# A separate step order for the second-layer stream of the last sequence, in a hand-scheduled five-engine transformer kernel

A Trainium2 kernel in raw Bass, reviewed for correctness before it was run.

## The reference

~~~python
import numpy as np
import jax
import jax.numpy as jnp
def _softmax(x, axis=-1):
    return jax.nn.softmax(x, axis=axis)
def _gelu(x):
    return jax.nn.gelu(x, approximate=True)
def _silu(x):
    return jax.nn.silu(x)
def _sigmoid(x):
    return jax.nn.sigmoid(x)
def _layernorm(x, axis=-1, eps=1e-05):
    m = jnp.mean(x, axis=axis, keepdims=True)
    v = jnp.var(x, axis=axis, keepdims=True)
    return (x - m) / jnp.sqrt(v + eps)
def _scatter_add(tgt, idx, src, axis=0):
    return tgt.at[idx].add(src)
def _segment_sum(src, seg, n):
    return jax.ops.segment_sum(src, seg, n)
kernel_name = 'mk_xattn_ffn_d2_seqx_r8_d4b351'
def setup_inputs(seed: int=0):
    np.random.seed(seed)
    _w = jnp.asarray
    def _rec_inputs():
        import jax
        import jax.numpy as jnp
        _rk = jax.random.key(seed)
        x = -0.0002928 + 1 * jax.random.normal(jax.random.fold_in(_rk, 1), (8, 256, 128), jnp.float32)
        _lenS = 256 - jax.random.randint(jax.random.fold_in(_rk, 7), (8,), 0, max(1, 256 // 4) + 1, jnp.int32)
        _lenS2 = 256 - jax.random.randint(jax.random.fold_in(_rk, 8), (8,), 0, max(1, 256 // 4) + 1, jnp.int32)
        _ctx_512P = jax.random.normal(jax.random.fold_in(_rk, 11), (8, 16, 64), jnp.float32)
        _ctx_512c = jax.random.dirichlet(jax.random.fold_in(_rk, 511), 0.3 * jnp.ones((16,), jnp.float32), (8, 256))
        _ctx_512t = jnp.einsum('bsk,bkd->bsd', _ctx_512c, _ctx_512P)
        _ctx_512t = _ctx_512t * jax.lax.rsqrt(jnp.mean(jnp.square(_ctx_512t)) + 1e-12) * 0.953939
        ctx_512 = 0.00222621 + 0.99962 * (_ctx_512t + 0.3 * jax.random.normal(jax.random.fold_in(_rk, 611), (8, 256, 64), jnp.float32))
        return (x, ctx_512)
    x, ctx_512 = _rec_inputs()
    def _L0_xattn_setup():
        import jax, jax.numpy as jnp
        import numpy as np
        B, T, TC, C, CC, H = (2, 256, 64, 128, 64, 16)
        D = C // H
        def _heads(t):
            b, l, _ = t.shape
            return t.reshape(b, l, H, D).transpose(0, 2, 1, 3)
        key = jax.random.key(seed)
        ks = jax.random.split(key, 18)
        w = lambda k, i, o: jax.random.normal(k, (i, o), jnp.float32) / np.sqrt(i).astype(np.float32)
        return {'x': jax.random.normal(ks[0], (B, T, C), jnp.float32), 'cross_input': jax.random.normal(ks[1], (B, TC, CC), jnp.float32), 'Wk': w(ks[2], C, C), 'bk': jnp.zeros((C,), jnp.float32), 'Wq': w(ks[3], C, C), 'bq': jnp.zeros((C,), jnp.float32), 'Wv': w(ks[4], C, C), 'bv': jnp.zeros((C,), jnp.float32), 'Wck': w(ks[5], CC, C), 'bck': jnp.zeros((C,), jnp.float32), 'Wcq': w(ks[6], C, C), 'bcq': jnp.zeros((C,), jnp.float32), 'Wcv': w(ks[7], CC, C), 'bcv': jnp.zeros((C,), jnp.float32), 'Wp': w(ks[8], C, C), 'bp': jnp.zeros((C,), jnp.float32)}
    _L0_xattn_all = _L0_xattn_setup()
    _L0_xattn_in = {k: v for k, v in _L0_xattn_all.items() if k in ('Wk', 'bk', 'Wq', 'bq', 'Wv', 'bv', 'Wck', 'bck', 'Wcq', 'bcq', 'Wcv', 'bcv', 'Wp', 'bp')}
    del _L0_xattn_all
    def _L0_ffn_setup():
        import jax, jax.numpy as jnp
        import numpy as np
        N_EMBD = 128
        NUM_EXPERTS = 8
        TOP_K = 2
        D_FF = 4 * N_EMBD
        B, S = (4, 256)
        key = jax.random.key(seed)
        ks = jax.random.split(key, 7)
        scale = lambda fan_in: 1.0 / np.sqrt(fan_in)
        x = jax.random.normal(ks[0], (B, S, N_EMBD), dtype=jnp.float32)
        W_router = jax.random.normal(ks[1], (N_EMBD, NUM_EXPERTS), dtype=jnp.float32) * scale(N_EMBD)
        b_router = jnp.zeros((NUM_EXPERTS,), dtype=jnp.float32)
        W1 = jax.random.normal(ks[2], (NUM_EXPERTS, N_EMBD, D_FF), dtype=jnp.float32) * scale(N_EMBD)
        b1 = jnp.zeros((NUM_EXPERTS, D_FF), dtype=jnp.float32)
        W2 = jax.random.normal(ks[3], (NUM_EXPERTS, D_FF, N_EMBD), dtype=jnp.float32) * scale(D_FF)
        b2 = jnpp = jnp.zeros((NUM_EXPERTS, N_EMBD), dtype=jnp.float32)
        return {'x': x, 'W_router': W_router, 'b_router': b_router, 'W1': W1, 'b1': b1, 'W2': W2, 'b2': b2}
    _L0_ffn_all = _L0_ffn_setup()
    _L0_ffn_in = {k: v for k, v in _L0_ffn_all.items() if k in ('W_router', 'b_router', 'W1', 'b1', 'W2', 'b2')}
    del _L0_ffn_all
    def _L1_xattn_setup():
        import jax, jax.numpy as jnp
        import numpy as np
        B, LQ, LK = (8, 256, 256)
        QD, KD, VD = (128, 64, 64)
        key = jax.random.key(seed)
        ks = jax.random.split(key, 9)
        s = 0.02
        return {'query': jax.random.normal(ks[0], (B, LQ, QD), jnp.float32), 'key': jax.random.normal(ks[1], (B, LK, KD), jnp.float32), 'value': jax.random.normal(ks[2], (B, LK, VD), jnp.float32), 'Wq': jax.random.normal(ks[3], (QD, QD), jnp.float32) * s, 'bq': jnp.zeros((QD,), jnp.float32), 'Wk': jax.random.normal(ks[4], (KD, QD), jnp.float32) * s, 'bk': jnp.zeros((QD,), jnp.float32), 'Wv': jax.random.normal(ks[5], (VD, QD), jnp.float32) * s, 'bv': jnp.zeros((QD,), jnp.float32)}
    _L1_xattn_all = _L1_xattn_setup()
    _L1_xattn_in = {k: v for k, v in _L1_xattn_all.items() if k in ('Wq', 'bq', 'Wk', 'bk', 'Wv', 'bv')}
    del _L1_xattn_all
    def _L1_ffn_setup():
        import jax, jax.numpy as jnp
        import numpy as np
        B, T, DIM = (2, 256, 128)
        H, DH, E, K = (16, 64, 8, 2)
        key = jax.random.key(seed)
        ks = jax.random.split(key, 7)
        s = 0.02
        return {'x': jax.random.normal(ks[0], (B, T, DIM), jnp.float32), 'Wq': jax.random.normal(ks[1], (H, DH, DIM), jnp.float32) * s, 'Wk': jax.random.normal(ks[2], (H, DH, DIM), jnp.float32) * s, 'Wv': jax.random.normal(ks[3], (E, DH, DIM), jnp.float32) * s, 'Ws': jax.random.normal(ks[4], (H, E, DIM), jnp.float32) * s, 'Wd': jax.random.normal(ks[5], (H, E, DIM), jnp.float32) * s, 'Wo': jax.random.normal(ks[6], (E, DIM, DH), jnp.float32) * s}
    _L1_ffn_all = _L1_ffn_setup()
    _L1_ffn_in = {k: v for k, v in _L1_ffn_all.items() if k in ('Wq', 'Wk', 'Wv', 'Ws', 'Wd', 'Wo')}
    del _L1_ffn_all
    return {'x': x, 'ctx_512': ctx_512, 'L0_xattn_Wk': _L0_xattn_in['Wk'], 'L0_xattn_bk': _L0_xattn_in['bk'], 'L0_xattn_Wq': _L0_xattn_in['Wq'], 'L0_xattn_bq': _L0_xattn_in['bq'], 'L0_xattn_Wv': _L0_xattn_in['Wv'], 'L0_xattn_bv': _L0_xattn_in['bv'], 'L0_xattn_Wck': _L0_xattn_in['Wck'], 'L0_xattn_bck': _L0_xattn_in['bck'], 'L0_xattn_Wcq': _L0_xattn_in['Wcq'], 'L0_xattn_bcq': _L0_xattn_in['bcq'], 'L0_xattn_Wcv': _L0_xattn_in['Wcv'], 'L0_xattn_bcv': _L0_xattn_in['bcv'], 'L0_xattn_Wp': _L0_xattn_in['Wp'], 'L0_xattn_bp': _L0_xattn_in['bp'], 'L0_ffn_W_router': _L0_ffn_in['W_router'], 'L0_ffn_b_router': _L0_ffn_in['b_router'], 'L0_ffn_W1': _L0_ffn_in['W1'], 'L0_ffn_b1': _L0_ffn_in['b1'], 'L0_ffn_W2': _L0_ffn_in['W2'], 'L0_ffn_b2': _L0_ffn_in['b2'], 'L1_xattn_Wq': _L1_xattn_in['Wq'], 'L1_xattn_bq': _L1_xattn_in['bq'], 'L1_xattn_Wk': _L1_xattn_in['Wk'], 'L1_xattn_bk': _L1_xattn_in['bk'], 'L1_xattn_Wv': _L1_xattn_in['Wv'], 'L1_xattn_bv': _L1_xattn_in['bv'], 'L1_ffn_Wq': _L1_ffn_in['Wq'], 'L1_ffn_Wk': _L1_ffn_in['Wk'], 'L1_ffn_Wv': _L1_ffn_in['Wv'], 'L1_ffn_Ws': _L1_ffn_in['Ws'], 'L1_ffn_Wd': _L1_ffn_in['Wd'], 'L1_ffn_Wo': _L1_ffn_in['Wo']}
def reference(x, ctx_512, L0_xattn_Wk, L0_xattn_bk, L0_xattn_Wq, L0_xattn_bq, L0_xattn_Wv, L0_xattn_bv, L0_xattn_Wck, L0_xattn_bck, L0_xattn_Wcq, L0_xattn_bcq, L0_xattn_Wcv, L0_xattn_bcv, L0_xattn_Wp, L0_xattn_bp, L0_ffn_W_router, L0_ffn_b_router, L0_ffn_W1, L0_ffn_b1, L0_ffn_W2, L0_ffn_b2, L1_xattn_Wq, L1_xattn_bq, L1_xattn_Wk, L1_xattn_bk, L1_xattn_Wv, L1_xattn_bv, L1_ffn_Wq, L1_ffn_Wk, L1_ffn_Wv, L1_ffn_Ws, L1_ffn_Wd, L1_ffn_Wo):
    import jax
    import jax.numpy as jnp
    def _L0_xattn_ref(x, cross_input, Wk, bk, Wq, bq, Wv, bv, Wck, bck, Wcq, bcq, Wcv, bcv, Wp, bp):
        import jax, jax.numpy as jnp
        import numpy as np
        B, T, TC, C, CC, H = (2, 256, 64, 128, 64, 16)
        D = C // H
        def _heads(t):
            b, l, _ = t.shape
            return t.reshape(b, l, H, D).transpose(0, 2, 1, 3)
        scale = np.float32(1.0 / np.sqrt(D))
        q = _heads(x @ Wq + bq)
        k = _heads(x @ Wk + bk)
        v = _heads(x @ Wv + bv)
        att = jnp.einsum('bhqd,bhkd->bhqk', q, k) * scale
        causal = jnp.tril(jnp.ones((T, T), bool))
        att = jnp.where(causal[None, None], att, -jnp.inf)
        y = jnp.einsum('bhqk,bhkd->bhqd', jax.nn.softmax(att, axis=-1), v)
        qc = _heads(x @ Wcq + bcq)
        kc = _heads(cross_input @ Wck + bck)
        vc = _heads(cross_input @ Wcv + bcv)
        attc = jnp.einsum('bhqd,bhkd->bhqk', qc, kc) * scale
        y = y + jnp.einsum('bhqk,bhkd->bhqd', jax.nn.softmax(attc, axis=-1), vc)
        y = y.transpose(0, 2, 1, 3).reshape(x.shape[0], T, C)
        return y @ Wp + bp
    def _L0_ffn_ref(x, W_router, b_router, W1, b1, W2, b2):
        import jax, jax.numpy as jnp
        import numpy as np
        N_EMBD = 128
        NUM_EXPERTS = 8
        TOP_K = 2
        D_FF = 4 * N_EMBD
        B, S = (4, 256)
        Bv, Sv, D = x.shape
        flat_x = x.reshape(-1, D)
        T = flat_x.shape[0]
        logits = flat_x @ W_router + b_router
        top_vals, top_idx = jax.lax.top_k(logits, TOP_K)
        neg_inf = jnp.full_like(logits, -jnp.inf)
        sparse_logits = neg_inf.at[jnp.arange(T)[:, None], top_idx].set(top_vals)
        router_weights = jax.nn.softmax(sparse_logits, axis=-1)
        final_output = jnp.zeros_like(flat_x)
        for e in range(NUM_EXPERTS):
            expert_mask = jnp.any(top_idx == e, axis=-1)
            h = jax.nn.relu(flat_x @ W1[e] + b1[e])
            y = h @ W2[e] + b2[e]
            w = router_weights[:, e] * expert_mask.astype(x.dtype)
            final_output = final_output + y * w[:, None]
        return final_output.reshape(Bv, Sv, D)
    def _L1_xattn_ref(query, key, value, Wq, bq, Wk, bk, Wv, bv):
        import jax, jax.numpy as jnp
        import numpy as np
        B, LQ, LK = (8, 256, 256)
        QD, KD, VD = (128, 64, 64)
        q = jnp.einsum('bld,de->ble', query, Wq) + bq
        k = jnp.einsum('bld,de->ble', key, Wk) + bk
        v = jnp.einsum('bld,de->ble', value, Wv) + bv
        scores = jnp.einsum('bqe,bke->bqk', q, k)
        attn = jax.nn.softmax(scores, axis=-1)
        out = jnp.einsum('bqk,bke->bqe', attn, v)
        return out
    def _L1_ffn_ref(x, Wq, Wk, Wv, Ws, Wd, Wo):
        import jax, jax.numpy as jnp
        import numpy as np
        B, T, DIM = (2, 256, 128)
        H, DH, E, K = (16, 64, 8, 2)
        scale = DH ** (-0.5)
        q = jnp.einsum('btc,hdc->bhtd', x, Wq)
        k = jnp.einsum('btc,hdc->bhtd', x, Wk)
        gate_v = jnp.einsum('btc,hec->bthe', x, Ws)
        w, sel = jax.lax.top_k(gate_v, K)
        wsig = jax.nn.sigmoid(w)
        oh = jax.nn.one_hot(sel, E, dtype=x.dtype)
        mix_v = jnp.einsum('bthk,bthke->bthe', wsig, oh)
        proj_v = jnp.einsum('btc,edc->bted', x, Wv)
        v = jnp.einsum('bthe,bted->bhtd', mix_v, proj_v)
        scores = jnp.einsum('bhid,bhjd->bhij', q * scale, k)
        probs = jax.nn.softmax(scores, axis=-1)
        attn = jnp.einsum('bhij,bhjd->bihd', probs, v)
        gate_o = jnp.einsum('btc,hec->bthe', x, Wd)
        _, sel_o = jax.lax.top_k(gate_o, K)
        mask_o = jax.nn.one_hot(sel_o, E, dtype=x.dtype).sum(axis=3)
        res = jnp.einsum('bthe,bthd,efd->bthf', mask_o, attn, Wo)
        return res.sum(axis=2)
    x = x + _L0_xattn_ref(_layernorm(x, axis=-1), ctx_512, L0_xattn_Wk, L0_xattn_bk, L0_xattn_Wq, L0_xattn_bq, L0_xattn_Wv, L0_xattn_bv, L0_xattn_Wck, L0_xattn_bck, L0_xattn_Wcq, L0_xattn_bcq, L0_xattn_Wcv, L0_xattn_bcv, L0_xattn_Wp, L0_xattn_bp)
    x = x + _L0_ffn_ref(_layernorm(x, axis=-1), L0_ffn_W_router, L0_ffn_b_router, L0_ffn_W1, L0_ffn_b1, L0_ffn_W2, L0_ffn_b2)
    x = x + _L1_xattn_ref(_layernorm(x, axis=-1), ctx_512, ctx_512, L1_xattn_Wq, L1_xattn_bq, L1_xattn_Wk, L1_xattn_bk, L1_xattn_Wv, L1_xattn_bv)
    x = x + _L1_ffn_ref(_layernorm(x, axis=-1), L1_ffn_Wq, L1_ffn_Wk, L1_ffn_Wv, L1_ffn_Ws, L1_ffn_Wd, L1_ffn_Wo)
    return x
_drawn_inputs = setup_inputs
def setup_inputs(seed=0):
    import zlib
    import numpy as np
    out = dict(_drawn_inputs(seed))
    spreads = {'L0_xattn_bk': (0.0, 0.8),
     'L0_xattn_bq': (0.0, 0.1),
     'L0_xattn_bv': (0.0, 0.1),
     'L0_xattn_bck': (0.0, 0.8),
     'L0_xattn_bcq': (0.0, 0.1),
     'L0_xattn_bcv': (0.0, 0.1),
     'L0_xattn_bp': (0.0, 0.1),
     'L0_ffn_b_router': (0.0, 0.1),
     'L0_ffn_b1': (0.0, 0.1),
     'L0_ffn_b2': (0.0, 0.1),
     'L1_xattn_bq': (0.0, 0.8),
     'L1_xattn_bk': (0.0, 0.8),
     'L1_xattn_bv': (0.0, 0.1)}
    factors = {'L1_xattn_Wq': 4.923,
     'L1_xattn_Wk': 4.907,
     'L1_ffn_Wq': 8.0,
     'L1_ffn_Wk': 8.0,
     'L1_ffn_Ws': 2.914}
    for name, (base, spread) in spreads.items():
        noise = np.random.default_rng([zlib.crc32(name.encode()), seed]).standard_normal(out[name].shape)
        drawn = base * np.exp(spread * noise) if base else spread * noise
        out[name] = jnp.asarray(drawn.astype(out[name].dtype))
    for name, factor in factors.items():
        out[name] = (out[name] * factor).astype(out[name].dtype)
    return out
~~~

## The kernel before

This version passed the check below.

Parts that the change does not touch are left out, as marked.

~~~python
from contextlib import ExitStack
import concourse.bass as bass
from concourse import mybir
F32 = mybir.dt.float32
F32R = mybir.dt.float32r
BF16 = mybir.dt.bfloat16
I32 = mybir.dt.int32
ALU = mybir.AluOpType
ACT = mybir.ActivationFunctionType
AX = mybir.AxisListType.X
P = 128
MASKED = -1.0e30
EPS = 1.0e-5
RSQRT_MAGIC = 0x5F3759DF
ROOT_SCALE, ROOT_LINEAR, ROOT_CONST = 0.612523505, -2.043154394, 1.876295593
SELF, CROSS = 0, 1
Q0, K0, QC, KC = range(4)
def transformer_program(nc, a, out):
    B, T, C = a["x"].shape
    CC = a["ctx_512"].shape[2]
    H = 16
    D = C // H
    NT = T // P
    G = H // 4
    E = a["L0_ffn_W_router"].shape[1]
    F = a["L0_ffn_W1"].shape[2]
    FC = F // P
    HB, DH, _ = a["L1_ffn_Wq"].shape
    PR = HB // 2
# ... lines 30 to 33 left out
    with ctx:
        def sb(name, shape, dt=F32):
            return ctx.enter_context(nc.sbuf_tensor(name, shape, dt))
        def sem(name):
            return ctx.enter_context(nc.semaphore(name))
        banks = [ctx.enter_context(nc.psum_tensor(f"bank{i}", [P, 512], F32)) for i in range(8)]
        BA, BB = banks[:4], banks[4:]
# ... lines 41 to 80 left out
        DV = D + 1
        va = sb("va", [P, 2, NT, H * DV + 32 - DV])
        negmax = sb("negmax", [P, 3 * D + P + 32])
        NPA = 9
# ... lines 85 to 115 left out
        NPB = 8
# ... lines 117 to 130 left out
        def dram(name, shape):
            return nc.dram_tensor(name, shape, F32, kind="Internal").ap()
# ... lines 133 to 172 left out
        PER_SEQ = dict(
# ... lines 174 to 182 left out
        S = {n: sem(n) for n in names}
        first_sem = min(s.num for s in S.values())
        assert max(s.num for s in S.values()) - first_sem == len(names) - 1
        seq_sems = range(first_sem, first_sem + len(names))
        biases = (a["L0_xattn_bq"], a["L0_xattn_bk"], a["L0_xattn_bcq"], a["L0_xattn_bck"])
        stack_loads_sp = [(raw0[:, Q0, :], a["L0_xattn_Wq"]), (raw0[:, K0, :], a["L0_xattn_Wk"])]
        stack_loads_sp += [(braw[4 * kind:4 * kind + 4, :], b.rearrange("(g n) -> g n", n=32)) for kind, b in enumerate(biases)]
        stack_loads_act = [(raw0[:, QC, :], a["L0_xattn_Wcq"]), (raw0[0:CC, KC, :], a["L0_xattn_Wck"])]
        row_loads = [
            (brow[0:1, 0, :], a["L0_xattn_bv"].unsqueeze(0)), (brow[0:1, 1, :], a["L0_xattn_bcv"].unsqueeze(0)),
            (brow[0:1, 2, :], a["L0_xattn_bp"].unsqueeze(0)), (brow[0:1, 3, :], a["L1_xattn_bv"].unsqueeze(0)),
            (brow[0:1, 4, 0:E], a["L0_ffn_b_router"].unsqueeze(0)),
            (wp0[:, :], a["L0_xattn_Wp"]), (wv0[:, :], a["L0_xattn_Wv"]), (wcv0[:, :], a["L0_xattn_Wcv"]),
            (b1_rows, a["L0_ffn_b1"].rearrange("e (c n) -> (e c) n", n=P)),
            (bqk_rows[0:1, :], a["L1_xattn_bq"].unsqueeze(0)), (bqk_rows[1:2, :], a["L1_xattn_bk"].unsqueeze(0)),
        ]
        last_loads = [
            (rawqk[:, 0], a["L1_ffn_Wq"].rearrange("h d c -> (h d) c").rearrange("(r p) c -> p r c", p=P)),
            (rawqk[:, 1], a["L1_ffn_Wk"].rearrange("h d c -> (h d) c").rearrange("(r p) c -> p r c", p=P)),
            (rawv, a["L1_ffn_Wv"].rearrange("e d c -> (e d) c").rearrange("(r p) c -> p r c", p=P)),
            (rawg[:, 0, :], a["L1_ffn_Ws"].rearrange("h e c -> (h e) c")),
            (rawg[:, 1, :], a["L1_ffn_Wd"].rearrange("h e c -> (h e) c")),
            (w_router[:, :], a["L0_ffn_W_router"]), (b2[:, :], a["L0_ffn_b2"]),
            (wq1[:, :], a["L1_xattn_Wq"]), (wk1[:, :], a["L1_xattn_Wk"]), (wv1[:, :], a["L1_xattn_Wv"]),
            (rawo[:, :, 0, :], a["L1_ffn_Wo"].rearrange("e f d -> f e d")),
            (rawo[:, :, 1, :], a["L1_ffn_Wo"].rearrange("e f d -> f e d")),
        ]
        expert_loads = [
            (w1[:, :, :], a["L0_ffn_W1"].rearrange("e c f -> c e f")),
            (w2[:, :, :, :], a["L0_ffn_W2"].rearrange("e (k p) n -> p e k n", p=P)),
        ]
        N_CONST = 4 + E + 3
        N_ZERO = 3
        N_SPREAD = 4 * 3
        turned_to = [wqk_t[:, k, 4 * i:4 * i + 4, :].rearrange("p r n -> p (r n)") for k in range(2) for i in range(2)]
        turned_to += [wv_t[:, :], wgate_t[:, :, :].rearrange("p k n -> p (k n)")]
        turned_to += [wo_t[:, 4 * i:4 * i + 4, :].rearrange("p r n -> p (r n)") for i in range(2)]
        turned_from = [[rawqk[:, k, 4 * i + r, :] for r in range(4)] for k in range(2) for i in range(2)]
        turned_from += [[rawv[:, r, :] for r in range(4)], [rawg[:, r, :] for r in range(2)],
                        [rawo[:, r, :, :].rearrange("p s d -> p (s d)") for r in range(4)],
                        [rawo[:, 4 + r, :, :].rearrange("p s d -> p (s d)") for r in range(4)]]
        N_TURN = len(turned_to)
        def norm_stats(link, inp, s):
            n = ln[s]
            for t in range(NT):
                link(nc.vector.bn_stats(n["stat"][:, t, :], inp[:, t, :]), wait=(t == NT - 1))
            for t in range(NT):
                link(nc.vector.bn_aggr(n["mv"][:, t, :], n["stat"][:, t, :]), wait=(t == NT - 1))
            link(nc.vector.tensor_scalar(n["ve"][:, :], n["mv"][:, :, 1], EPS, None, ALU.add))
            link(nc.vector.tensor_scalar(n["rstd"][:, :].bitcast(I32), n["ve"][:, :].bitcast(I32), -0.5, float(RSQRT_MAGIC),
                                         ALU.mult, ALU.add))
        def norm_root(link, s):
            n = ln[s]
            ve, sq, half, rstd = n["ve"], n["sq"], n["half"], n["rstd"]
            link(nc.vector.tensor_tensor(sq[:, :], rstd[:, :], rstd[:, :], ALU.mult))
            link(nc.vector.scalar_tensor_tensor(half[:, :], sq[:, :], ROOT_SCALE, ve[:, :], ALU.mult, ALU.mult))
            link(nc.vector.scalar_tensor_tensor(sq[:, :], half[:, :], ROOT_LINEAR, half[:, :], ALU.add, ALU.mult))
            link(nc.vector.scalar_tensor_tensor(rstd[:, :], sq[:, :], ROOT_CONST, rstd[:, :], ALU.add, ALU.mult))
            link(nc.vector.tensor_tensor(sq[:, :], rstd[:, :], rstd[:, :], ALU.mult))
            link(nc.vector.scalar_tensor_tensor(half[:, :], sq[:, :], -0.5, ve[:, :], ALU.mult, ALU.mult))
            link(nc.vector.scalar_tensor_tensor(rstd[:, :], half[:, :], 1.5, rstd[:, :], ALU.add, ALU.mult))
        def norm_apply(inp, s, done):
            n = ln[s]
            for t in range(NT):
                ins = nc.vector.tensor_scalar(n["xn"][:, t, :], inp[:, t, :], n["mv"][:, t, 0:1], n["rstd"][:, t:t + 1],
                                              ALU.subtract, ALU.mult)
            ins.then_inc(done, 1)
        def top2_vector(link, vals, n, bufs, parts=(0, 1)):
            f1, f2, ta, tb = [b[:, 0:n * E].rearrange("p (n e) -> p n e", e=E) for b in bufs[:4]]
            v, m = vals.rearrange("p (n e) -> p n e", e=E), bufs[4][:, 0:n]
            def wide(s):
                return s.unsqueeze(2).broadcast_to([P, n, E])
            ranks = rank[:, :].unsqueeze(1).broadcast_to([P, n, E])
            for f, src in ((f1, v), (f2, ta)):
                if (f is f1 and 0 in parts) or (f is f2 and 1 in parts):
                    link(nc.vector.tensor_reduce(m, src, AX, ALU.max))
                    link(nc.vector.tensor_tensor(tb, src, wide(m), ALU.is_ge))
                    link(nc.vector.tensor_tensor(tb, tb, ranks, ALU.mult))
                    link(nc.vector.tensor_reduce(m, tb, AX, ALU.max))
                    link(nc.vector.tensor_tensor(f, tb, wide(m), ALU.is_equal))
                    if f is f1:
                        link(nc.vector.scalar_tensor_tensor(ta, f, MASKED, v, ALU.mult, ALU.add))
            if 1 in parts:
                link(nc.vector.tensor_tensor(f1, f1, f2, ALU.add))
        MAXS = [(CROSS, qt, j, gp) for qt in range(NT) for gp in range(2) for j in range(4)]
        MAXS += [(SELF, 0, j, None) for j in range(4)]
        MAXS += [(SELF, 1, j, gp) for gp in range(2) for j in range(4)]
        NS = len(MAXS)
        NBLK = NS // 4
        PER_J = 7
        assert NS == 4 * PER_J == 28
        KINDS = (Q0, K0, QC, KC)
        E_TURN, E_BIAS = 3, 6
        HEADS_OUT = [(0, CROSS), (1, CROSS), (0, SELF), (1, SELF), (2, CROSS), (3, CROSS), (2, SELF), (3, SELF)]
        OUT_AT = {4: 0, 5: 1, 7: 2, 8: 3, 11: 4, 12: 5}
        def tile_at(pair, k, i):
            return (2 * (PER_J * pair + k) + i) % NPA
        def heads_out_of(e):
            pair, k, i = e // (2 * PER_J), e // 2 % PER_J, e % 2
            return 4 * pair + i + (0 if k < 4 else 2)
        x_tiles = a["x"].rearrange("b (t p) c -> p (b t) c", p=P)
        ctx_tiles = a["ctx_512"].rearrange("b (t p) c -> p (b t) c", p=P)
        out_tiles = out.rearrange("b (t p) c -> p (b t) c", p=P)
        def run(name, first, end):
            return [(name, i) for i in range(first, end)]
        STEPS_A = [("a_values", 0), *run("a_max", 0, 7), ("a_shift", 0), *run("a_score", 0, 14), ("f_load", 0),
                   ("a_lastpv", 0), ("a_heads", 0), ("a_project", 0), ("c_kv", 0), ("a_norm2", 0),
                   ("a_norm2_apply", 0), ("a_router", 0), *run("a_expert", 0, 5), ("f_norm", 0),
                   ("a_expert", 5), ("a_expert", 6), ("f_norm_apply", 0), ("a_expert", 7), ("a_last", 0),
                   ("c_norm", 0), ("f_stack", 0), ("c_norm_apply", 0), ("f_stack", 1), ("c_q", 0), ("f_stack", 2),
                   ("c_max", 0), ("f_stack", 3), ("c_turn", 0), ("f_stack", 4), ("f_stack", 5), ("c_out", 0),
                   ("f_stack", 6), ("f_stack", 7)]
        STEPS_B = [("b_norm", 0), ("b_norm_apply", 0), ("b_gates", 0), ("b_split", 0), ("b_top2", 0),
                   *run("b_split", 1, 5), ("b_top2", 1), *run("b_split", 5, 8), ("b_top2", 2), *run("b_max", 0, 4), ("b_fill", 0), *run("b_max", 4, 8),
                   ("b_shift", 0), ("b_score", 0), ("b_mix", 0), ("b_score", 1), ("b_mix", 1),
                   ("b_score", 2), ("b_score", 3), ("b_attend", 0), ("b_score", 4), ("b_score", 5),
                   ("b_attend", 1), ("b_score", 6), ("b_score", 7), ("b_attend", 2), ("b_attend", 3),
                   ("b_weigh", 0), ("b_gather", 0), ("b_gather", 1), ("b_out", 0)]
        AFTER_A = (60, 62, 63, 64, 65, 65, 65, 67, 67, 67, 67, 69, 71, 72, 72, 72, 75, 76, 76, 76, 77, 80, 81, 82, 82, 85, 86, 86, 86, 90, 98, 99, 105, 105, 106, 112, 113, 114, 114, 117, 117, 117)
        assert len(AFTER_A) == len(STEPS_B)
        LAST_B, LAST_AFTER = STEPS_B, AFTER_A
        def stream_b(q):
            return (LAST_B, LAST_AFTER) if q == B - 1 else (STEPS_B, AFTER_A)
        def maxima_before(q, half):
            steps = stream_b(q)[0]
            place = steps.index(("b_mix", half))
            count = sum(name == "b_max" for name, _ in steps[:place])
            assert count < 8 or steps.index(("b_shift", 0)) < place
            return count
        def merged():
            timed = []
            for q in range(B):
                for k, (name, i) in enumerate(STEPS_A):
                    timed.append((q * len(STEPS_A) + k, 0, name, i, q + 1 if name[0] == "f" else q))
                for k, (name, i) in enumerate(stream_b(q)[0]):
                    timed.append((q * len(STEPS_A) + stream_b(q)[1][k], k + 1, name, i, q))
            once_after = {("a_max", n): ("s_turn", n) for n in range(NBLK)}
            once_after[("a_shift", 0)] = ("s_turn", NBLK)
            order = [("f_load", 0, 0), ("s_first", 0, 0), ("f_norm", 0, 0), ("f_norm_apply", 0, 0), ("s_cols", 0, 0)]
            order += [("f_stack", u, 0) for u in range(4)] + [("s_rows", 0, 0)]
            order += [("f_stack", u, 0) for u in range(4, 8)] + [("s_bias", 0, 0)]
            for _, _, name, i, q in sorted(timed, key=lambda step: step[:2]):
                if q < B:
                    order.append((name, i, q))
                if q == 0 and (name, i) in once_after:
                    order.append(once_after[(name, i)] + (0,))
            return order
        def sequences(steps):
            now = [0]
            def upto(name, n):
                return PER_SEQ[name] * now[0] + n
            with nc.Block(no_gpsimd_drain=True) as block:
                @block.sync
                def _(sp):
                    def f_load(_):
                        q = now[0]
                        if q > 0:
                            sp.wait_ge(S["f_xt"], upto("f_xt", 0))
                        sp.dma_start(cx_f[:, :, :], ctx_tiles[:, q * NT:(q + 1) * NT, :]).then_inc(S["f_in"], 16)
                        if q > 0:
                            sp.wait_ge(S["a_x1"], upto("a_x1", 0))
                        sp.dma_start(x_f[:, :, :], x_tiles[:, q * NT:(q + 1) * NT, :]).then_inc(S["f_in"], 16)
                    def s_first(_):
                        for dst, src in stack_loads_sp:
                            sp.dma_start(dst, src).then_inc(s_w_stack, 16)
                        for dst, src in row_loads:
                            sp.dma_start(dst, src).then_inc(s_w_rows, 16)
                        for dst, src in last_loads:
                            sp.dma_start(dst, src).then_inc(s_w_last, 16)
                    def b_gates(_):
                        sp.wait_ge(S["b_pvc"], upto("b_pvc", 2))
                        sp.dma_start(pv_d.rearrange("t p e d -> p t (e d)"), pvs[:, :, :]).then_inc(S["b_pd"], 16)
                    def b_split(u):
                        if u != 2:
                            return
                        sp.wait_ge(S["b_pd"], upto("b_pd", 16))
                        for t in range(NT):
                            sp.dma_start(pvr[64 * t:64 * t + 64, :, :],
                                         pv_d[t].rearrange("(g s) e d -> (s e) g d", s=T8)).then_inc(S["b_pr"], 16)
                    def b_top2(i):
                        if i != 2:
                            return
                        sp.wait_ge(S["b_mw"], upto("b_mw", 1))
                        sp.dma_start(mix_d.rearrange("t g s e h -> (g s) t (e h)"), mix[:, :, :]).then_inc(S["b_md"], 16)
                        sp.dma_start(sel_d.rearrange("(t g) s h e -> (g s) t (h e)", t=NT),
                                     top_b[0][:, :].rearrange("p (k t n) -> p k t n", k=2, t=NT)[:, 1]).then_inc(S["b_md"], 16)
                    def b_fill(_):
                        sp.wait_ge(S["b_md"], upto("b_md", 32))
                        sp.wait_ge(S["b_bz"], upto("b_bz", 1))
                        for t in range(NT):
                            for i in range(T8):
                                sp.dma_start(bd_v[64 * t + 8 * i:64 * t + 8 * i + 8, :, i, :],
                                             mix_d[t, :, i].rearrange("g e h -> e g h")).then_inc(S["b_dm"], 16)
                    def b_mix(half):
                        if half != 1:
                            return
                        for t in range(NT):
                            sp.wait_ge(S["b_ve"], upto("b_ve", 3 + t))
                            sp.dma_start(v_d[t].rearrange("g s h d -> (s h) g d"), vb[:, t, :, 0:DH]).then_inc(S["b_vd"], 16)
                        sp.wait_ge(S["b_bz"], upto("b_bz", 2))
                        for i in range(T8):
                            sp.dma_start(bd_o[HB * i:HB * i + HB, :, i, :],
                                         sel_d[:, i].rearrange("n h e -> h n e")).then_inc(S["b_do"], 16)
                        sp.wait_ge(S["b_vd"], upto("b_vd", 32))
                        for t in range(NT):
                            sp.dma_start(vb[:, t, :, 0:DH], v_d[t].rearrange("g s h d -> (g s) h d")).then_inc(S["b_vr"], 16)
                    def b_attend(hg):
                        sp.wait_ge(S["b_at"], upto("b_at", 2 * hg + 2))
                        sp.dma_start(at_d.rearrange("t g s h d -> (g s) t h d")[:, :, 4 * hg:4 * hg + 4, :],
                                     at[:, :, 4 * hg:4 * hg + 4, :]).then_inc(S["b_ad"], 16)
                    def b_weigh(_):
                        sp.wait_ge(S["b_ad"], upto("b_ad", 64))
                        for half in range(2):
                            for t in range(NT):
                                n = TG * t + 8 * half
                                sp.dma_start(atr[:, n:n + 8, :],
                                             at_d[t, 8 * half:8 * half + 8].rearrange("g s h d -> (s h) g d"))\
                                    .then_inc(S["b_ar1" if half else "b_ar0"], 16)
                    def b_out(_):
                        sp.wait_ge(S["b_xo"], upto("b_xo", NT))
                        sp.dma_start(out_tiles[:, now[0] * NT:(now[0] + 1) * NT, :], x_b[:, :, :]).then_inc(S["a_out"], 16)
                        if now[0] == B - 1:
                            sp.wait_ge(S["a_out"], upto("a_out", 16))
                    own = dict(f_load=f_load, s_first=s_first, b_gates=b_gates, b_split=b_split, b_top2=b_top2, b_fill=b_fill, b_mix=b_mix,
                               b_attend=b_attend, b_weigh=b_weigh, b_out=b_out)
                    for name, i, q in steps:
                        if name in own:
                            now[0] = q
                            own[name](i)
                @block.tensor
                def _(pe):
                    def turn_tokens(bank, src, done):
                        for t in range(NT):
                            mm = pe.transpose(bank[:, t * P:(t + 1) * P], src[:, t, :], ident[:, :])
                        mm.then_inc(done, 1)
                    def add_mask(dst, mask, n):
                        return pe.matmul(dst, ident_b[:, :], mask[:, :].unsqueeze(1).broadcast_to([P, n, P]),
                                         start=False, stop=True, skip_group_check=True)
                    def s_first(_):
                        pe.wait_ge(s_const, N_CONST)
                        pe.wait_ge(s_lo, 3)
# ... lines 424 to 431 left out
                    def s_rows(_):
                        pe.wait_ge(s_w_rows, 16 * len(row_loads))
                        for i in range(2):
                            pe.matmul(BB[1][:, 3:4], brow[0:1, i, :], ones[0:1, 0:1], start=(i == 0), stop=(i == 1))
# ... lines 436 to 444 left out
                    def s_turn(n):
                        if n == 0:
                            pe.wait_ge(s_w_last, 16 * len(last_loads))
                            pe.wait_ge(s_biased, 3)
                        if n >= 4:
# ... lines 450 to 670 left out
                    def c_out(_):
# ... lines 672 to 676 left out
                        mm.then_inc(S["c_o1"], 1)
                    def b_norm_apply(_):
                        if now[0] == 0:
                            pe.wait_ge(s_turnc, N_TURN)
                        pe.wait_ge(S["b_xn"], upto("b_xn", 1))
                        turn_tokens(BB[2], xn_b, S["b_xt"])
                    def b_gates(_):
                        pe.wait_ge(S["b_xc"], upto("b_xc", 1))
                        for t in range(NT):
# ... lines 686 to 688 left out
                        for t in range(NT):
                            pe.matmul(BB[t][:, :], xnT_b[:, t * P:(t + 1) * P], wv_t[:, :], start=True, stop=True)\
                              .then_inc(S["b_pvj"], 1)
                    def b_split(u):
                        if u == 1:
                            pe.wait_ge(S["b_gc"], upto("b_gc", 1))
# ... lines 695 to 701 left out
                        mm.then_inc(S["b_qkp"], 1)
                    def b_max(m):
                        qt, pp = m // 4, m % 4
                        if m == 0:
# ... lines 706 to 711 left out
                        for c in range(2):
                            for j in range(2):
# ... lines 714 to 717 left out
                                if c == 1:
                                    mm.then_inc(S["b_s"], 1)
                    def b_shift(_):
                        pe.wait_ge(S["b_mx"], upto("b_mx", 16))
                        for half in range(2):
                            if 6 <= maxima_before(now[0], half) < 8:
                                pe.wait_ge(S["b_ve"], upto("b_ve", NT * half + NT))
                        turn_tokens(BB[2], negc, S["b_ct"])
                    def b_score(pr):
                        halves = [slice(64 * i, 64 * i + 64) for i in range(2)]
                        if pr == 0:
# ... lines 729 to 737 left out
                        for i in range(2):
                            c = 64 * i + 2 * pr + i
                            pe.matmul(BB[i][:, :].rearrange("p (k q) -> p k q", k=NT),
                                      ident_r[halves[i], c:c + 1].broadcast_to([64, P]),
                                      cT[halves[i], :].unsqueeze(1).broadcast_to([64, NT, T]), start=False, stop=True,
                                      skip_group_check=True).then_inc(S["b_st"], 1)
                    def b_mix(half):
                        if half == 0:
                            pe.wait_ge(S["b_dm"], upto("b_dm", 16 * NT * T8))
# ... lines 747 to 756 left out
                        for i in range(T8):
                            g = T8 * half + i
                            for t in range(NT):
# ... lines 760 to 762 left out
                                if i == T8 - 1:
                                    mm.then_inc(S["b_mm"], 1)
                    def b_attend(hg):
                        pe.wait_ge(S["b_ex"], upto("b_ex", 4 * hg + 4))
                        if hg == 0:
                            pe.wait_ge(S["b_vr"], upto("b_vr", 16 * NT))
                            pe.wait_ge(S["b_ve"], upto("b_ve", 2 * NT))
                        for qt in range(NT):
# ... lines 771 to 778 left out
                            mm.then_inc(S["b_pv"], 1)
                    def b_gather(half):
                        if half == 0:
                            pe.wait_ge(S["b_ex"], upto("b_ex", HB))
# ... lines 783 to 789 left out
                        mm.then_inc(S["b_z"], 1)
                    def b_out(_):
                        pe.wait_ge(S["b_zc"], upto("b_zc", 2))
                        pe.wait_ge(S["b_at"], upto("b_at", 8))
# ... lines 794 to 800 left out
                    own = dict(s_first=s_first, s_cols=s_cols, s_rows=s_rows, s_bias=s_bias, s_turn=s_turn,
                               f_norm_apply=f_norm_apply, f_stack=f_stack, a_values=a_values, a_max=a_max, a_shift=a_shift,
                               a_score=a_score, a_lastpv=a_lastpv, a_heads=a_heads, a_project=a_project, a_norm2_apply=a_norm2_apply,
                               a_router=a_router, a_expert=a_expert, c_kv=c_kv, c_norm_apply=c_norm_apply, c_q=c_q,
                               c_max=c_max, c_turn=c_turn, c_out=c_out, b_norm_apply=b_norm_apply,
                               b_gates=b_gates, b_split=b_split, b_max=b_max, b_shift=b_shift, b_score=b_score,
                               b_mix=b_mix, b_attend=b_attend, b_gather=b_gather, b_out=b_out)
                    for name, i, q in steps:
                        if name in own:
# ... lines 810 to 812 left out
                def _(act):
                    def s_first(_):
                        for dst, src in stack_loads_act:
                            act.dma_start(dst, src).then_inc(s_w_stack, 16)
                        act.wait_ge(s_zero, N_ZERO)
                        act.wait_ge(s_w_stack, 16 * (len(stack_loads_sp) + len(stack_loads_act)))
                        for kind in range(4):
                            rows = CC if kind == KC else P
# ... lines 821 to 829 left out
                    def s_turn(n):
                        act.wait_ge(s_turned, n + 1)
                        width = P * len(turned_from[n])
                        nc.scalar.copy(turned_to[n], BB[n % 4][:, 0:width]).then_inc(s_turnc, 1)
                    def f_norm_apply(_):
# ... lines 835 to 898 left out
                    def c_turn(_):
                        act.wait_ge(S["c_pt"], upto("c_pt", 1))
                        nc.scalar.copy(p1T[:, :, :].rearrange("p t n -> p (t n)"), BA[1][:, :]).then_inc(S["c_pc"], 1)
                    def b_norm_apply(_):
                        act.wait_ge(S["b_xt"], upto("b_xt", 1))
                        nc.scalar.copy(xnT_b[:, :], BB[2][:, 0:T]).then_inc(S["b_xc"], 1)
                    def b_gates(_):
                        for t in range(NT):
                            act.wait_ge(S["b_pvj"], upto("b_pvj", t + 1))
                            nc.scalar.copy(pvs[:, t, :], BB[t][:, :]).then_inc(S["b_pvc"], 1)
                        act.wait_ge(S["b_gc"], upto("b_gc", 1))
                        nc.scalar.activation(eg[:, :, :], gates[:, 0, :, :], ACT.Exp, scale=-1.0).then_inc(S["b_sg"], 1)
                    def b_split(u):
                        act.wait_ge(S["b_qkp"], upto("b_qkp", u + 1))
                        r = 2 * (u % 4)
                        nc.scalar.copy(qk_hi[:, u // 4, r:r + 2, :].rearrange("p r n -> p (r n)"),
                                       BB[(u + 2) % 4][:, :]).then_inc(S["b_hi"], 1)
                    def b_score(pr):
                        for h in (2 * pr, 2 * pr + 1):
                            act.wait_ge(S["b_st"], upto("b_st", h + 1))
                            if h >= NPB:
                                act.wait_ge(S["b_pv"], upto("b_pv", 2 * ((h - NPB) // 4 + 1)))
                            nc.scalar.activation(pb[:, h % NPB, :], BB[h % 2][:, :], ACT.Exp, scale=SC1).then_inc(S["b_ex"], 1)
                    def b_mix(half):
                        for t in range(NT):
                            act.wait_ge(S["b_mm"], upto("b_mm", NT * half + t + 1))
                            nc.scalar.copy(vb[:, t, 8 * half:8 * half + 8, 0:DH],
                                           BB[2 + t][:, :].rearrange("p (g d) -> p g d", d=DH)).then_inc(S["b_ve"], 1)
                    def b_gather(half):
                        act.wait_ge(S["b_z"], upto("b_z", half + 1))
                        nc.scalar.copy(zT[:, :, 64 * half:64 * half + 64].rearrange("p e (g s) -> p g s e", s=T8),
                                       BB[half][:, :].rearrange("p (g s e) -> p g s e", s=T8, e=E)).then_inc(S["b_zc"], 1)
                    own = dict(s_first=s_first, s_cols=s_cols, s_turn=s_turn,
                               f_norm_apply=f_norm_apply, f_stack=f_stack, a_values=a_values, a_score=a_score, a_project=a_project,
                               a_norm2_apply=a_norm2_apply, a_router=a_router, a_expert=a_expert, c_kv=c_kv, c_norm_apply=c_norm_apply, c_q=c_q,
                               c_max=c_max, c_turn=c_turn, b_norm_apply=b_norm_apply, b_gates=b_gates,
                               b_split=b_split, b_score=b_score, b_mix=b_mix, b_gather=b_gather)
                    for name, i, q in steps:
                        if name in own:
# ... lines 938 to 940 left out
                def _(pool):
                    def s_first(_):
# ... lines 943 to 957 left out
                        nc.gpsimd.memset(va[:, :, :, 0:H * DV].rearrange("p s t (h d) -> p s t h d", d=DV)[:, :, :, :, D:DV],
                                         1.0).then_inc(s_const, 1)
                    def b_gates(_):
                        if now[0] == 0:
                            pool.wait_ge(s_spread, N_SPREAD)
                        if now[0] > 0:
                            pool.wait_ge(S["b_z"], upto("b_z", 0))
                        nc.gpsimd.memset(bd[:, :], 0.0).then_inc(S["b_bz"], 1)
                    def b_mix(half):
                        if half == 1:
                            pool.wait_ge(S["b_mm"], upto("b_mm", 2 * NT))
                            nc.gpsimd.memset(bd[:, :], 0.0).then_inc(S["b_bz"], 1)
                    def a_score(n):
# ... lines 971 to 974 left out
                        for e in (2 * n, 2 * n + 1):
                            pool.wait_ge(S["a_ex"], upto("a_ex", e + 1))
                            own_keys = pa[:, e % NPA, :].rearrange("p (g q) -> p g q", g=blocks)[:, :, 0:P]
                            nc.gpsimd.affine_select(out=own_keys, in_=own_keys, compare_op=ALU.is_ge, fill=0.0, base=0,
                                                    pattern=[[0, blocks], [1, P]], channel_multiplier=-1).then_inc(S["a_sl"], 1)
                    own = dict(s_first=s_first, b_gates=b_gates, b_mix=b_mix, a_score=a_score)
                    for name, i, q in steps:
                        if name in own:
# ... lines 983 to 985 left out
                def _(dve):
# ... lines 987 to 1004 left out
                    def s_cols(_):
                        dve.wait_ge(s_w_stack, 16 * (len(stack_loads_sp) + len(stack_loads_act)))
                        for r in range(3):
                            nc.vector.tensor_copy(bspread.rearrange("p (j r) -> p j r", r=32)[:, :, r * D:(r + 1) * D],
# ... lines 1009 to 1152 left out
                    def c_out(_):
# ... lines 1154 to 1161 left out
                        ins.then_inc(S["c_x"], 1)
                    def b_norm(_):
                        dve.wait_ge(S["c_x"], upto("c_x", 1))
                        norm_stats(link, x_mid, "b")
                        norm_root(link, "b")
                    def b_norm_apply(_):
                        norm_apply(x_mid, "b", S["b_xn"])
                        if now[0] > 0:
                            dve.wait_ge(S["a_out"], upto("a_out", 0))
                        nc.vector.tensor_copy(x_b[:, :, :], x_mid[:, :, :]).then_inc(S["b_x1"], 1)
                    def b_gates(_):
                        dve.wait_ge(S["b_g"], upto("b_g", 1))
                        nc.vector.tensor_copy(gates[:, :, :, :].rearrange("p k t n -> p t k n"),
                                              BB[3][:, :].rearrange("p (t k n) -> p t k n", t=NT, k=2)).then_inc(S["b_gc"], 1)
                    def b_split(u):
                        r = 2 * (u % 4)
                        lo = qk_lo[:, u // 4, r:r + 2, :].rearrange("p r n -> p (r n)")
                        hi = qk_hi[:, u // 4, r:r + 2, :].rearrange("p r n -> p (r n)")
                        dve.wait_ge(S["b_hi"], upto("b_hi", u + 1))
                        nc.vector.tensor_tensor(lo, BB[(u + 2) % 4][:, :], hi.bitcast(F32), ALU.subtract).then_inc(S["b_lo"], 1)
                    def b_max(m):
                        qt, pp = m // 4, m % 4
                        for j in range(2):
# ... lines 1185 to 1187 left out
                            nc.vector.tensor_reduce(negc[:, qt, c:c + 3:2], BB[(n + 2) % 4][:, :].rearrange("p (h k) -> p h k", h=2),
                                                    AX, ALU.max, negate=True).then_inc(S["b_mx"], 1)
                    def b_shift(_):
                        dve.wait_ge(S["b_ct"], upto("b_ct", 1))
                        nc.vector.tensor_copy(cT[:, :], BB[2][:, 0:T]).then_inc(S["b_cc"], 1)
                    chosen = top_b[0][:, :].rearrange("p (k t n) -> p k t n", k=2, t=NT)
                    def b_top2(i):
                        if i < 2:
                            dve.wait_ge(S["b_gc"], upto("b_gc", 1))
# ... lines 1197 to 1201 left out
                        nc.vector.tensor_tensor(mix[:, :, :].rearrange("p t (e h) -> p t h e", e=E),
                                                eg[:, :, :].rearrange("p t (h e) -> p t h e", e=E),
                                                chosen[:, 0].rearrange("p t (h e) -> p t h e", e=E), ALU.mult).then_inc(S["b_mw"], 1)
                    def b_attend(hg):
                        for qt in range(NT):
                            heads = BB[2 + qt][:, 0:4 * (DH + 1)].rearrange("p (h d) -> p h d", d=DH + 1)
# ... lines 1208 to 1210 left out
                            nc.vector.tensor_tensor(at[:, qt, 4 * hg:4 * hg + 4, :], heads[:, :, 0:DH],
                                                    rec.unsqueeze(2).broadcast_to([P, 4, DH]), ALU.mult).then_inc(S["b_at"], 1)
                    def b_out(_):
                        for t in range(NT):
                            dve.wait_ge(S["b_ro"], upto("b_ro", t + 1))
# ... lines 1216 to 1218 left out
                    own = dict(s_first=s_first, s_cols=s_cols, s_rows=s_rows, s_bias=s_bias,
                               f_norm=f_norm, f_norm_apply=f_norm_apply, f_stack=f_stack, a_values=a_values, a_max=a_max, a_shift=a_shift, a_score=a_score,
                               a_lastpv=a_lastpv, a_heads=a_heads, a_project=a_project, a_norm2=a_norm2, a_norm2_apply=a_norm2_apply, a_router=a_router,
                               a_expert=a_expert, a_last=a_last, c_norm=c_norm, c_norm_apply=c_norm_apply, c_max=c_max, c_out=c_out,
                               b_norm=b_norm, b_norm_apply=b_norm_apply, b_gates=b_gates, b_split=b_split, b_max=b_max, b_shift=b_shift,
                               b_top2=b_top2, b_attend=b_attend, b_out=b_out)
                    for name, i, q in steps:
                        if name in own:
# ... lines 1227 to 1230 left out
_INS = ['x', 'ctx_512', 'L0_xattn_Wk', 'L0_xattn_bk', 'L0_xattn_Wq', 'L0_xattn_bq', 'L0_xattn_Wv', 'L0_xattn_bv',
# ... lines 1232 to 1235 left out
def kernel(**inputs):
# ... lines 1237 to 1242 left out
    for name in _INS:
        v = _np.ascontiguousarray(inputs[name])
        arrays[f"in_{name}_dram"] = v
        aps[name] = nc.dram_tensor(f"in_{name}_dram", v.shape, _mybir.dt.from_np(v.dtype), kind="ExternalInput").ap()
    out = nc.dram_tensor("out_0_dram", inputs["x"].shape, _mybir.dt.float32, kind="ExternalOutput").ap()
# ... lines 1248 to 1251 left out
~~~

## The change

Each sequence's stream-B steps are normally interleaved with the next sequence's stream-A steps. The last sequence has no successor to overlap with, so it gets its own order, `LAST_B`. That order brings the top-2 gating and the mix-matrix fill forward, so their DRAM round trips run under the splits and the first score maxima. All its steps are placed at position 60 through `LAST_AFTER`, just past the end of its own stream A.

~~~diff
--- before.py
+++ after.py
@@ -299,9 +299,14 @@
                    ("b_attend", 1), ("b_score", 6), ("b_score", 7), ("b_attend", 2), ("b_attend", 3),
                    ("b_weigh", 0), ("b_gather", 0), ("b_gather", 1), ("b_out", 0)]
         AFTER_A = (60, 62, 63, 64, 65, 65, 65, 67, 67, 67, 67, 69, 71, 72, 72, 72, 75, 76, 76, 76, 77, 80, 81, 82, 82, 85, 86, 86, 86, 90, 98, 99, 105, 105, 106, 112, 113, 114, 114, 117, 117, 117)
         assert len(AFTER_A) == len(STEPS_B)
-        LAST_B, LAST_AFTER = STEPS_B, AFTER_A
+        LAST_B = [("b_norm", 0), ("b_norm_apply", 0), ("b_gates", 0), *run("b_split", 0, 2), *run("b_top2", 0, 3), ("b_fill", 0),
+                  *run("b_split", 2, 8), ("b_max", 0), ("b_max", 1), ("b_mix", 0), ("b_mix", 1), *run("b_max", 2, 8),
+                  ("b_shift", 0), *run("b_score", 0, 4), ("b_attend", 0), ("b_score", 4), ("b_score", 5),
+                  ("b_attend", 1), ("b_score", 6), ("b_score", 7), ("b_attend", 2), ("b_attend", 3),
+                  ("b_weigh", 0), ("b_gather", 0), ("b_gather", 1), ("b_out", 0)]
+        LAST_AFTER = [60] * len(LAST_B)
         def stream_b(q):
             return (LAST_B, LAST_AFTER) if q == B - 1 else (STEPS_B, AFTER_A)
         def maxima_before(q, half):
             steps = stream_b(q)[0]
~~~

## The check

The check is the build for the chip, then a run in the instruction-level simulator with its race detector on. The run must end, and the outputs must be finite and agree with the reference within bounds. The ways it can end:

A. it passes
B. a data race: two accesses to the same memory (SBUF, PSUM or DRAM) that nothing orders, a PSUM bank conflict among them
C. a semaphore race: a wait that different increments can meet, or an increment or clear that is not ordered with a wait and can change what the wait sees
D. deadlock or hang: instructions wait on each other for ever, whether the build finds the cycle, the simulator stops, or the run times out
E. NaN or inf turns up in an output or on the way
F. wrong values: finite, but they differ from the reference by more than the check allows
G. a read of memory that was never written or still holds another tile's data, or an access out of bounds
H. the build refuses the kernel: no space, an operand or instruction that the hardware rules do not allow, or a check of the builder such as low-precision accumulation
I. the chip stops the program with an error

## The review, before the run

**Where the steps land in the merged order (least trusted).** `merged()` sorts by `(q * len(STEPS_A) + after, k + 1)`.

- `STEPS_A` has 56 entries: `a_values` is 0, `a_score` 9–22, `f_load` 23, `a_expert` 31–35, 37, 38 and 40, `c_out` 53, and the last `f_stack` 55.
- `AFTER_A` has 42 entries, and its last three, all 117, belong to `("b_gather", 0), ("b_gather", 1), ("b_out", 0)`.
- With B = 8, those three steps of sequence 6 sit at 6·56 + 117 = 453.
- Every step of `LAST_B` sits at 7·56 + 60 = 452.

So the whole stream B of sequence 7 is emitted before the gather and output of sequence 6. Before the change only `b_norm` had offset 60. The next step had 62, so it came after the previous sequence's tail at 61. `b_norm` only writes the norm scratch from `x_mid`, so that overlap was harmless.

**Consequence on Vector.** In `b_norm_apply` of sequence 7 the engine executes `dve.wait_ge(S["a_out"], upto("a_out", 0))`, with now = 7.

- The final wait `upto("a_out", 16)` and the single DMA per sequence imply 16 per sequence, so this wait is for 112.
- In the code shown, only `b_out` on Sync increments `a_out`. Sequences 0–5 give 96.
- The missing 16 come from `b_out` of sequence 6. On Sync it stands after all of sequence 7's steps, and it waits on `b_xo`.
- That `b_xo` comes from Vector's `b_out` of sequence 6, which stands behind the blocked wait in Vector's own queue.

Vector therefore waits for itself.

**A second, independent cycle.** Pool's `b_gates` waits for `b_z >= upto("b_z", 0)`, which is 14 at two per sequence.

- Sequences 0–5 give 12. The other two come from PE's `b_gather` of sequence 6, now after PE's steps of sequence 7.
- PE's `b_mix(0)` waits on `b_dm`, which needs Sync's `b_fill`.
- `b_fill` waits on `b_bz` from that Pool memset.

**How the rest stops.** `b_xn` is incremented before Vector's wait, so PE still transposes, computes the gates and issues both `pvs` matmuls. Scalar copies `pvs`, then waits for `b_gc`. PE stops no later than `b_split(1)` on `b_gc`. Sync stores `pvs`, then waits for `b_mw` in `b_top2(2)`. No engine can advance.

**Could a race be reported first?**
- BB[2] and BB[3]: Vector's `b_attend(3)` reads of sequence 6 precede `b_xn` of sequence 7 in Vector order, and PE waits on `b_xn`.
- BB[0] and BB[1]: PE's `b_attend(3)` of sequence 6 waited for `b_ex` = 16, so the exponentials have read them.
- BB[2] before `b_split(0)`: PE waits for `b_xc`.
- `x_b` and `bd` are exactly what the two blocked waits protect, so neither is overwritten.
- `atr` is loaded by `b_weigh` of sequence 6, and no later load of it is reached.

**The internal order of `LAST_B`, taken alone.**
- `maxima_before` gives 2 for both halves, so its assertion passes and the `6 <= ... < 8` branch in `b_shift` is skipped.
- `b_split(2)` on Sync now follows `b_fill`, so `pvr` loads later. It still precedes `b_mix`.
- `b_top2(0..2)` needs only `b_gc` and `eg`.
- The bank waits inside `b_mix` and `b_max` are not visible, so some doubt remains there. They are not reached.

**Other checks.** Shapes, dtypes, allocations and arithmetic are unchanged. `LAST_AFTER` matches `LAST_B` in length. An offset of at least 62 would have put the tail of sequence 6 first.

Chances: A 2%, B 2%, C 1%, D 93%, E 0.5%, F 0.5%, G 0.5%, H 0.5%, I 0%.

Forecast: D.

## The result

The version deadlocked.

~~~text
DeadlockException: Deadlock detected!
simulate(): machine quiescent with 64 timeline(s) still parked — deadlock:
  core 0 I-10140: parked on SemWait { wait: SyncWait { sync_type: semaphore, id: 199, ant_name: Some("b_z"), wait_mode: sem_ge_imm, wait_value: Some(14), wait_reg: None }, receive_overhead_ns: 35 }
  core 0 I-10142: parked on DeviceAcquire { device: Engine { engine: Pool, component: WAIT_STAGE }, role: OTHER, parts: DeviceParts { mask: 65535, mode: 0 } }
  core 0 I-13595: parked on SemWait { wait: SyncWait { sync_type: semaphore, id: 203, ant_name: Some("a_out"), wait_mode: sem_ge_imm, wait_value: Some(112), wait_reg: None }, receive_overhead_ns: 7 }
  core 0 I-13597: parked on DeviceAcquire { device: Engine { engine: DVE, component: WAIT_STAGE }, role: OTHER, parts: DeviceParts { mask: 65535, mode: 0 } }
  core 0 I-13599: parked on DeviceAcquire { device: Engine { engine: DVE, component: WAIT_STAGE }, role: OTHER, parts: DeviceParts { mask: 65535, mode: 0 } }
  core 0 I-13601: parked on DeviceAcquire { device: Engine { engine: DVE, component: WAIT_STAGE }, role: OTHER, parts: DeviceParts { mask: 65535, mode: 0 } }
  core 0 I-13603: parked on DeviceAcquire { device: Engine { engine: DVE, component: WAIT_STAGE }, role: OTHER, parts: DeviceParts { mask: 65535, mode: 0 } }
  core 0 I-13605: parked on DeviceAcquire { device: Engine { engine: DVE, component: WAIT_STAGE }, role: OTHER, parts: DeviceParts { mask: 65535, mode: 0 } }
  core 0 I-13607: parked on DeviceAcquire { device: Engine { engine: DVE, component: WAIT_STAGE }, role: OTHER, parts: DeviceParts { mask: 65535, mode: 0 } }
  core 0 I-13609: parked on DeviceAcquire { device: Engine { engine: DVE, component: WAIT_STAGE }, role: OTHER, parts: DeviceParts { mask: 65535, mode: 0 } }
  core 0 I-13611: parked on DeviceAcquire { device: Engine { engine: DVE, component: WAIT_STAGE }, role: OTHER, parts: DeviceParts { mask: 65535, mode: 0 } }
  core 0 I-13725: parked on DeviceAcquire { device: Engine { engine: Pool, component: WAIT_STAGE }, role: OTHER, parts: DeviceParts { mask: 65535, mode: 0 } }
  core 0 I-511: parked on SemWait { wait: SyncWait { sync_type: semaphore, id: 183, ant_name: Some("b_mw"), wait_mode: sem_ge_imm, wait_value: Some(8), wait_reg: None }, receive_overhead_ns: 0 }
  core 0 I-7280: parked on DeviceAcquire { device: Engine { engine: PE, component: WAIT_STAGE }, role: OTHER, parts: DeviceParts { mask: 65535, mode: 0 } }
[cut]
~~~

## The repair

A later version passed the same check. Against the failing version:

~~~diff
--- before.py
+++ after.py
@@ -299,19 +299,19 @@
                    ("b_attend", 1), ("b_score", 6), ("b_score", 7), ("b_attend", 2), ("b_attend", 3),
                    ("b_weigh", 0), ("b_gather", 0), ("b_gather", 1), ("b_out", 0)]
         AFTER_A = (60, 62, 63, 64, 65, 65, 65, 67, 67, 67, 67, 69, 71, 72, 72, 72, 75, 76, 76, 76, 77, 80, 81, 82, 82, 85, 86, 86, 86, 90, 98, 99, 105, 105, 106, 112, 113, 114, 114, 117, 117, 117)
         assert len(AFTER_A) == len(STEPS_B)
         LAST_B = [("b_norm", 0), ("b_norm_apply", 0), ("b_gates", 0), *run("b_split", 0, 2), *run("b_top2", 0, 3), ("b_fill", 0),
                   *run("b_split", 2, 8), ("b_max", 0), ("b_max", 1), ("b_mix", 0), ("b_mix", 1), *run("b_max", 2, 8),
                   ("b_shift", 0), *run("b_score", 0, 4), ("b_attend", 0), ("b_score", 4), ("b_score", 5),
                   ("b_attend", 1), ("b_score", 6), ("b_score", 7), ("b_attend", 2), ("b_attend", 3),
                   ("b_weigh", 0), ("b_gather", 0), ("b_gather", 1), ("b_out", 0)]
-        LAST_AFTER = [60] * len(LAST_B)
+        LAST_AFTER = [64] * len(LAST_B)
         def stream_b(q):
             return (LAST_B, LAST_AFTER) if q == B - 1 else (STEPS_B, AFTER_A)
         def maxima_before(q, half):
             steps = stream_b(q)[0]
             place = steps.index(("b_mix", half))
             count = sum(name == "b_max" for name, _ in steps[:place])
             assert count < 8 or steps.index(("b_shift", 0)) < place
             return count
         def merged():
~~~

## Why

**The lines.** `LAST_AFTER = [60] * len(LAST_B)` gives every stream-B step of the last sequence the same place. `merged()` sorts on `q * len(STEPS_A)` plus that place, then on `k + 1`.

- `STEPS_A` has 56 entries and there are eight sequences, so all of sequence 7's stream B gets 7·56 + 60 = 452.
- Sequence 6 still uses `AFTER_A`, whose last three entries are 117. Its two `b_gather` steps and its `b_out` get 6·56 + 117 = 453.

Every engine walks the same list. Each therefore meets all of sequence 7's stream B before the last three steps of sequence 6. In the passing version only `b_norm` of sequence 7 stood at 452, and `b_norm_apply` stood at 454, behind that tail.

**The cycle through Vector and Sync.**
- Vector, in code order, reaches `b_norm_apply` of sequence 7 and executes `dve.wait_ge(S["a_out"], upto("a_out", 0))`. At 16 per sequence the value is 112. Sequences 0 to 5 supply 96, and the missing 16 belong to Sync's `b_out` of sequence 6.
- Sync, in code order, reaches `b_top2` of sequence 7 before that `b_out`. There it executes `sp.wait_ge(S["b_mw"], upto("b_mw", 1))`, which is 8.
- The eighth `b_mw` comes from Vector's `b_top2` of sequence 7, which stands after Vector's blocked wait.

The message shows both ends: `a_out` with `wait_value: Some(112)` and `b_mw` with `wait_value: Some(8)`. The row of DVE entries parked on `WAIT_STAGE` fits work queued behind the first.

**The cycle through Pool.** Pool's `b_gates` of sequence 7 waits for `b_z` at 14, which the message also shows. The last two increments come from PE's `b_gather` steps of sequence 6, which now follow PE's `b_mix(0)` of sequence 7. That step waits on `b_dm`, which Sync's `b_fill` produces after a `b_bz` from the Pool memset behind the blocked wait. Freeing Vector alone would not have freed the kernel.

**The repair.** Its one changed line is `LAST_AFTER = [64] * len(LAST_B)`. Stream B of sequence 7 now starts at 392 + 64 = 456, behind 453. In each engine's order sequence 6 gathers and stores its output first, so the increments that take `b_z` to 14 and `a_out` to 112 no longer stand behind stream-B steps of sequence 7.

This is a cure: the waits remain, and they still keep `x_b` and `bd` from being overwritten early. The new order inside `LAST_B` is untouched and passed with the repair, so it was not at fault.

An offset of 61 would tie at 453, and the `k + 1` key would still put most of sequence 7's stream B first. By the sort, 62 is the smallest whole offset that clears the tail (not run).

**Not settled.** The list of parked timelines is cut, so the exact waits of PE and Scalar are not shown. The message also does not say which of the two cycles closed first. Nothing shown explains why 64 was chosen rather than 62.

## On a chip

It would hang on a chip too, because both cycles are in the kernel's own semaphore waits and each engine runs its own instruction stream in order, apart from weight loads that TensorE pulls ahead of matmuls. The Trainium skill's "Debugging Trainium Hangs" lists an unsatisfiable set of semaphore waits as a cause of kernel hangs, and such a run ends in an execution timeout. No chip run is shown.

## The review in hindsight

The review was right, and its forecast of D matches the run. The deciding step was turning the offsets into absolute places: "Every step of `LAST_B` sits at 7·56 + 60 = 452", against 453 for the tail of sequence 6. It then gave 112 for `a_out`, 14 for `b_z` and a Sync stop on `b_mw`, all of which the message shows.

One link could have been firmer. "That `b_xo` comes from Vector's `b_out` of sequence 6" rests on an increment in lines left out. The printed lines close the cycle without it: Sync's `b_out` of sequence 6 stands behind Sync's wait on `b_mw`, and Vector's `b_top2` behind the blocked wait is what raises `b_mw`. The review named that Sync wait only as a symptom.

## What to carry to other kernels

When one iteration of a software-pipelined schedule gets its own offsets, convert them to absolute places and compare them with the tail of the iteration before, ties included. Then list the waits that ask for everything up to the previous iteration, here `upto(..., 0)`, and check that the step supplying the last increment stands earlier in its engine's order. Follow that supplier's own queue too, since it may be held behind a wait of the newer iteration.
